# A change to a kernel

A Trainium2 kernel in raw Bass for eight cores. Each change is traced through the code before it is run; then its result is given, and at the end why.

## The inputs

The reference program's inputs, by name, type and shape, before any split over the cores:

~~~text
L0_attn_hidden_states: float32 [16, 2048, 1024]
L0_attn_Wq: float32 [1024, 1024]
L0_attn_bq: float32 [1024]
L0_attn_Wk: float32 [1024, 1024]
L0_attn_bk: float32 [1024]
L0_attn_Wv: float32 [1024, 1024]
L0_attn_bv: float32 [1024]
L0_attn_Wo: float32 [1024, 1024]
L0_attn_bo: float32 [1024]
L0_attn_rel_k: float32 [41, 64]
L0_attn_rel_v: float32 [41, 64]
L0_ffn_rhs: float32 [1024, 1024]
L1_attn_Wq: float32 [256, 1024]
L1_attn_Wk: float32 [256, 1024]
L1_attn_Wv: float32 [1024, 1024]
L1_attn_Wo: float32 [1024, 1024]
L1_attn_gamma: float32 [16]
L1_attn_beta: float32 [16]
L1_ffn_w_gate: float32 [4096, 1024]
L1_ffn_w_up: float32 [4096, 1024]
L1_ffn_w_down: float32 [1024, 4096]
~~~

## The kernel

This version passes the check below. Parts that the changes do not touch are left out, as marked.

~~~python
import numpy as np
import ml_dtypes
from contextlib import ExitStack
import concourse.bass as bass
import concourse.mybir as mybir
from concourse.bass_utils import run_bass_kernel_spmd
F32 = mybir.dt.float32
BF16 = mybir.dt.bfloat16
F8 = mybir.dt.float8e4
ALU = mybir.AluOpType
AT = mybir.ActivationFunctionType
AX = mybir.AxisListType
# ... lines 13 to 22 left out
WCH = 2048
WITEM = [(n, o) for n in ("wg", "wu", "wd") for o in range(0, 8 * INNER, WCH)]
MAGIC = 12582912.0
# ... lines 26 to 35 left out
    def sem(self, name):
        if name not in self.named:
            self.named[name] = self.nc.alloc_semaphore(name=name)
        return self.named[name]
# ... lines 40 to 100 left out
def constants(pr):
# ... lines 102 to 120 left out
    keep("sws", [128, 4], F32)
# ... lines 122 to 124 left out
    with ExitStack() as ps:
# ... lines 126 to 132 left out
        with nc.Block() as blk:
            def pool_prog(g):
# ... lines 135 to 140 left out
                g.memset(t["cst"][:, 1:2], MAGIC)
# ... lines 142 to 165 left out
            def dve_prog(v):
                v.wait_ge(c_zero, 1)
                v.wait_ge(c_ld, 16 * 16)
                v.tensor_scalar(t["rkd"][:], relk[:], relk[:, 0:1], None, ALU.subtract)
                v.tensor_scalar(t["bk0"][:], bk[:], relk[:, 0:1], None, ALU.add)
                v.tensor_scalar(t["bk40"][:], bk[:], relk[:, 40:41], None, ALU.add)
                v.tensor_tensor(t["rvd"][:], rvf[:], rv0f[:], ALU.subtract)
                v.tensor_tensor(t["dva"][:, 0:64], rv40b[:], rv0b[:], ALU.subtract)
                v.tensor_tensor(t["dvb"][:, 64:128], rv40b[:], rv0b[:], ALU.subtract).then_inc(c_done, 1)
            blk.vector(dve_prog)
    return t
def phase_qkv(pr, t):
    nc, d = pr.nc, pr.d
    with ExitStack() as ps:
# ... lines 180 to 218 left out
        with nc.Block() as blk:
# ... lines 220 to 228 left out
            def sp_prog(s):
# ... lines 230 to 243 left out
                for G in range(NG):
# ... lines 245 to 248 left out
                    for r in range(4):
                        if 4 * (G + 1) + r + 1 < NTILE:
                            load(4 * (G + 1) + r + 1)
                        for p in (2 * r, 2 * r + 1):
                            n = G * 8 + p
                            cols = slice(qt * 512, (qt + 1) * 512)
                            s.wait_ge(ev_act, 3 * n + 1)
                            s.dma_start(out=d["h_q"].ap()[sq, p, :, cols], in_=qst[n % 2][:]).then_inc(q_st[n % 2], 16)
                            s.wait_ge(ev_act, 3 * n + 2)
                            s.dma_start(out=d["h_k0"].ap()[sq, p, :, cols], in_=k0st[n % 2][:]).then_inc(k0_st[n % 2], 16)
                            s.wait_ge(ev_act, 3 * n + 3)
                            s.dma_start(out=d["h_k40"].ap()[sq, p, :, cols], in_=k40st[n % 2][:]).then_inc(k40_st[n % 2], 16)
# ... lines 261 to 366 left out
            def dve_prog(v):
# ... lines 368 to 373 left out
                def norm(g):
                    c = slice(g, g + 1)
# ... lines 376 to 378 left out
                    v.tensor_scalar(nmr[:, c], mv[:, 2 * g:2 * g + 1], -1.0, rstd[:, c],
                                    ALU.mult, ALU.mult).then_inc(rstd_ok, 1)
                    v.tensor_scalar(xn[:], xt[g % 3][:], mv[:, 2 * g:2 * g + 1], rstd[:, c], ALU.subtract, ALU.mult)
# ... lines 382 to 384 left out
                    v.tensor_scalar(t["ls0"][:, c], amax[:, c], 1e-12, 1.0 / 127.0, ALU.max, ALU.mult)
# ... lines 386 to 388 left out
                    v.tensor_scalar(xs[:], xn[:], rq[:, c], MAGIC, ALU.mult, ALU.add)
# ... lines 390 to 392 left out
                    v.tensor_scalar(xqb[g % 2][:], xs[:], MAGIC, None, ALU.subtract).then_inc(xqb_ok, 1)
                v.wait_ge(v_ld, 50)
                v.tensor_tensor(vrow40[:], vrow0[:], rvu[:], ALU.add)
                v.drain()
                v.tensor_tensor(vrow0[:], vrow0[:], rvt[:], ALU.add)
                v.drain()
                stats(0)
                for g in range(4):
                    stats(g + 1)
                    norm(g)
                for G in range(NG):
                    for r in range(4):
                        g = 4 * (G + 1) + r
                        if g < NTILE:
                            if g + 1 < NTILE:
                                stats(g + 1)
                            norm(g)
                        m = 4 * G + r
                        if m >= 2:
                            v.wait_ge(v0_st[m % 2], 16 * (m // 2))
                            v.wait_ge(v40_st[m % 2], 16 * (m // 2))
                        for hf in range(2):
                            v.wait_ge(v_ok, 2 * m + hf + 1)
                            for dst, row, last in ((v0st, vrow0, False), (v40st, vrow40, True)):
                                ins = v.tensor_tensor(
                                    AP(dst[m % 2], hf * 4 * 192, [[NPAIR * 192, 128], [192, 4], [128, 2], [1, 64]]),
                                    pv[hf][:].rearrange("p (a b c) -> p a b c", b=2, c=64),
                                    row[:, hf * 512:(hf + 1) * 512].rearrange("p (a b c) -> p a b c", b=2, c=64), ALU.add)
                            ins.then_inc(v_ev, 1)
            blk.vector(dve_prog)
NU = 64
def window(qt, ci):
    lo = max(qt * 512, ci * 128 - 32)
    hi = min(qt * 512 + 512, ci * 128 + 160)
    return (lo, hi) if lo < hi else None
def mask_window(qt, ci):
    lo = max(qt * 512, ci * 128 - 32)
    hi = min(qt * 512 + 512, ci * 128 + 128)
    return (lo, hi) if lo < hi else None
def phase_attn(pr, t):
    nc, d = pr.nc, pr.d
    NP = NSEQ * NPAIR
    N = NP * NU
    UN = [(qt, ci) for qt in range(4) for ci in range(NT)]
    WIN = [window(qt, ci) for qt, ci in UN]
    MSK = [mask_window(qt, ci) for qt, ci in UN]
    nwin = np.cumsum([w is not None for w in WIN])
    nmsk = np.cumsum([m is not None for m in MSK])
    wins = lambda u: int(nwin[-1]) * (u // NU) + int(nwin[u % NU])
    msks = lambda u: int(nmsk[-1]) * (u // NU) + int(nmsk[u % NU])
    NA = 4
    REL_AT, FLIP_AT, BAND_AT = (8, 9, 11, 12), (26, 28), (50, 52, 54, 56)
    EV_AT, INV_AT, FAR_AT = 2, 23, 14
    FILL_AT = [k for k in range(31, 39) for _ in range(2)] + [k for k in range(45, 53) for _ in range(2)]
    with ExitStack() as ps:
        qq = [pr.sbuf(ps, f"b_q{i}", [128, T], BF16) for i in range(2)]
        k0 = [pr.sbuf(ps, f"b_k0{i}", [128, T], BF16) for i in range(2)]
        k40 = [pr.sbuf(ps, f"b_k40{i}", [128, T], BF16) for i in range(2)]
        v0 = [pr.sbuf(ps, f"b_v0{i}", [128, NT * 192], BF16) for i in range(2)]
        v40 = [pr.sbuf(ps, f"b_v40{i}", [128, NT * 192], BF16) for i in range(2)]
        tt = [[pr.sbuf(ps, f"b_t{i}{h}", [128, NT * TBLK], BF16) for h in range(2)] for i in range(2)]
        rsb = pr.sbuf(ps, "b_rsb", [128, 2 * NT * TBLK], BF16)
        ex = [pr.sbuf(ps, f"b_ex{i}", [128, 1024], BF16) for i in range(NA)]
        am = [pr.sbuf(ps, f"b_am{i}", [128, 2 * 160], BF16) for i in range(3)]
        strip = [pr.sbuf(ps, f"b_strip{i}", [128, NT * 2 * 192], BF16) for i in range(2)]
        ab = pr.sbuf(ps, "b_ab", [128, NT * 2 * MR], BF16)
        abt = pr.sbuf(ps, "b_abt", [2 * MR, T], BF16)
        abs_ = pr.sbuf(ps, "b_abs", [2 * MR, T], BF16)
        ea = [pr.sbuf(ps, f"b_ea{i}", [128, T], F32) for i in range(2)]
        eb = [pr.sbuf(ps, f"b_eb{i}", [128, T], F32) for i in range(2)]
        zc = pr.sbuf(ps, "b_zc", [128, 32], F32)
        zr = pr.sbuf(ps, "b_zr", [128, 32], F32)
        rz = pr.sbuf(ps, "b_rz", [128, T], F32)
        of = [pr.sbuf(ps, f"b_of{i}", [128, 512], F32) for i in range(2)]
        ob = pr.sbuf(ps, "b_ob", [128, T], BF16)
        sc = [pr.psum(ps, f"b_sc{i}", [128, 1024]) for i in range(2)]
        oo = [pr.psum(ps, f"b_oo{i}", [128, 512]) for i in range(4)]
        relb, flipb, bandb = oo[2:4], [b[:].bitcast(BF16) for b in oo[0:2]], oo[0:2]
        NW = len(WITEM)
        wf = [pr.sbuf(ps, f"b_wf{i}", [128, WCH], F32) for i in range(2)]
        wc = pr.sbuf(ps, "b_wc", [128, WCH], BF16)
        w8 = [pr.sbuf(ps, f"b_w8{i}", [128, WCH], F8) for i in range(2)]
# ... lines 475 to 486 stand in the diff
        mk_ok, wn_ok, ev_ok = pr.sem("b_mk_ok"), pr.sem("b_wn_ok"), pr.sem("b_ev_ok")
        r_ok, r_ev, t_wr, t_ld, tf_ok = (pr.sem("b_r_ok"), pr.sem("b_r_ev"), pr.sem("b_t_wr"),
                                         pr.sem("b_t_ld"), pr.sem("b_tf_ok"))
        s_wr, a_ld, at_ok, at_ev = pr.sem("b_s_wr"), pr.sem("b_a_ld"), pr.sem("b_at_ok"), pr.sem("b_at_ev")
        at_wr, at_ld = pr.sem("b_at_wr"), pr.sem("b_at_ld")
        z_wr, z_ld, zr_ok, zr_wr, rz_ld = (pr.sem("b_z_wr"), pr.sem("b_z_ld"), pr.sem("b_zr_ok"),
                                           pr.sem("b_zr_wr"), pr.sem("b_rz_ld"))
        bd_ok, fin_ok, o_st = pr.sem("b_bd_ok"), pr.sem("b_fin_ok"), pr.sem("b_o_st")
        with nc.Block() as blk:
            def pool_prog(g):
                g.memset(ones[:], 1.0)
                g.memset(strip[0][:], 0.0)
                g.memset(strip[1][:], 0.0).then_inc(z_ok, 1)
                for n in ("wo", "wqk2", "wv2", "wo2"):
                    g.dma_start(out=d["h_" + n].ap(), in_=d[n].ap()).then_inc(cast_ok, 16)
                def fetch(n):
                    if n >= 2 * NW:
                        return
                    nm, o = WITEM[n % NW]
                    g.dma_start(out=wf[n % 2][:], in_=d[nm].ap()[:, o:o + WCH]).then_inc(wf_ld[n % 2], 16)
                def turn(n):
                    if n < NW:
                        g.wait_ge(ws_ok, n + 1)
# ... lines 510 to 530 stand in the diff
                            continue
                        u = P * NU + v
                        qt, ci = UN[v]
                        lo, hi = WIN[v]
                        o = lo - (ci * 128 - 32)
                        g.wait_ge(ex_ok, u + 1)
                        if P >= 2:
                            g.wait_ge(s_wr, 16 * 4 * (P - 1))
                        g.tensor_copy(
                            AP(strip[P % 2], ci * 384 + o, [[NT * 384, 128], [192, 2], [1, hi - lo]]),
                            AP(ex[u % NA], lo - qt * 512, [[1024, 128], [512, 2], [1, hi - lo]])).then_inc(wn_ok, 1)
                g.wait_ge(cast_ok, 64)
                for i in range(2):
                    g.wait_ge(w8_st[i], 16 * NW // 2)
            blk.gpsimd(pool_prog)
            def sp_prog(s):
                def load_q(P):
                    i, sq, p = P % 2, P // NPAIR, P % NPAIR
                    if P >= 2:
                        s.wait_ge(qk_ok, NU * (P - 1))
                    s.dma_start(out=qq[i][:], in_=d["h_q"].ap()[sq, p]).then_inc(q_ld[i], 16)
                def load(P):
                    i, sq, p = P % 2, P // NPAIR, P % NPAIR
                    if P >= 2:
                        s.wait_ge(av_ok, NU * (P - 1))
                    s.dma_start(out=k0[i][:], in_=d["h_k0"].ap()[sq, p]).then_inc(qk_ld[i], 16)
                    s.dma_start(out=k40[i][:], in_=d["h_k40"].ap()[sq, p]).then_inc(qk_ld[i], 16)
                    s.dma_start(out=v0[i][:], in_=d["h_v0"].ap()[sq, p]).then_inc(v_ld[i], 16)
                    s.dma_start(out=v40[i][:], in_=d["h_v40"].ap()[sq, p]).then_inc(v_ld[i], 16)
                def skew_out(P):
                    i = P % 2
                    s.wait_ge(r_ev, 4 * (P + 1))
                    for h in range(2):
                        s.dma_start(out=AP(d["h_t"].ap().tensor, (i * 2 + h) * 128 * TROW + 12,
                                           [[TROW + 1, 128], [1, NT * TBLK]]),
                                    in_=rsb[:, h * NT * TBLK:(h + 1) * NT * TBLK]).then_inc(t_wr, 16)
                def skew_in(P):
                    i = P % 2
                    s.wait_ge(t_wr, 32 * (P + 1))
                    if P >= 2:
                        s.wait_ge(qk_ok, NU * (P - 1))
                    for h in range(2):
                        s.dma_start(out=tt[i][h][:], in_=d["h_t"].ap()[i, h, :, 0:NT * TBLK]).then_inc(t_ld, 16)
                def strips(P, qt):
                    a, b = max(4 * qt - 1, 0), (NT if qt == 3 else 4 * qt + 3)
                    s.wait_ge(wn_ok, wins(P * NU + qt * 16 + 15))
                    s.dma_start(out=d["h_strip"].ap()[P % 2, :, a * 384:b * 384],
                                in_=strip[P % 2][:, a * 384:b * 384]).then_inc(s_wr, 16)
                def sums(P):
                    i = P % 2
                    s.wait_ge(ev_ok, 8 * (P + 1))
                    s.dma_start(out=d["h_z"].ap()[P, 0:1, :], in_=ea[i][64:65, :]).then_inc(z_wr, 16)
                    s.dma_start(out=d["h_z"].ap()[P, 1:2, :], in_=eb[i][0:1, :]).then_inc(z_wr, 16)
                def diag(P):
                    s.wait_ge(s_wr, 16 * 4 * (P + 1))
                    if P >= 1:
                        s.wait_ge(at_ok, 2 * P)
                    for h in range(2):
                        s.dma_start(out=AP(ab, h * MR, [[NT * 2 * MR, 128], [2 * MR, NT], [1, MR]]),
                                    in_=AP(d["h_strip"].ap().tensor, (P % 2) * 128 * NT * 384 + h * 192 + 12,
                                           [[NT * 384 + 1, 128], [384, NT], [1, MR]])).then_inc(a_ld, 16)
                def sums_in(P):
                    s.wait_ge(z_wr, 32 * (P + 1))
                    if P >= 1:
                        s.wait_ge(zr_ok, P)
                    s.dma_start(out=zc[:].rearrange("p (a b) -> p a b", b=16),
                                in_=AP(d["h_z"].ap().tensor, P * 2 * T, [[16, 128], [T, 2], [1, 16]])).then_inc(z_ld, 16)
                def inverse(P):
                    s.wait_ge(zr_ok, P + 1)
                    s.dma_start(out=AP(d["h_rz"].ap().tensor, P * 2 * T, [[16, 128], [T, 2], [1, 16]]),
                                in_=zr[:].rearrange("p (a b) -> p a b", b=16)).then_inc(zr_wr, 16)
                    s.wait_ge(zr_wr, 16 * (P + 1))
                    if P >= 1:
                        s.wait_ge(fin_ok, 4 * P)
                    for h in range(2):
                        s.dma_start(out=rz[64 * h:64 * h + 64, :],
                                    in_=AP(d["h_rz"].ap().tensor, (P * 2 + h) * T, [[0, 64], [1, T]])).then_inc(rz_ld, 16)
                def shift_out(P):
                    s.wait_ge(at_ev, 2 * (P + 1))
                    s.dma_start(out=d["h_ab"].ap()[P % 2, :, 64:64 + T], in_=abt[:]).then_inc(at_wr, 16)
# ... lines 611 to 659 left out
            def pe_prog(pe):
                def scores(u):
# ... lines 662 to 671 left out
                    kc = slice(ci * 128, ci * 128 + 128)
                    split = min(max(ci * 128 - q0, 0), 512)
                    first = True
                    for tab, a, b in ((k40[i], 0, split), (k0[i], split, 512)):
                        if a < b:
                            for h in range(2):
                                hr = slice(64 * h, 64 * h + 64)
# ... lines 679 to 682 left out
                    for h in range(2):
                        s_ = sc[u % 2][:, h * 512:(h + 1) * 512]
                        tb = tt[i][h]
                        for b in (ci, ci + 1, ci - 1):
# ... lines 687 to 693 left out
                            elif b == ci + 1:
# ... lines 695 to 734 left out
                def rel(P, n):
                    i, h, half = P % 2, n // 2, n % 2
                    hr = slice(64 * h, 64 * h + 64)
# ... lines 738 to 745 left out
                    for j in range(8):
                        b = half * 8 + j
# ... lines 748 to 771 left out
                for u in range(N + NU):
# ... lines 773 to 777 left out
                    if P == 8 and v == 6:
                        pe.wait_ge(z_ok, 1)
                        pe.wait_ge(ws_ok, NW)
                        pe.wait_ge(ev_ok, 8 * P)
                        pe.matmul(relb[1][:, 0:NW], ones[:], wacc[:], start=True, stop=True).then_inc(tot_ok, 1)
                    if P + 1 < NP and v in REL_AT:
                        rel(P + 1, REL_AT.index(v))
                    if P >= 1 and v in FLIP_AT:
                        flip(P - 1, FLIP_AT.index(v))
                    if P >= 1 and v in BAND_AT:
                        band(P - 1, BAND_AT.index(v))
            blk.tensor(pe_prog)
            def act_prog(a):
                for u in range(N):
                    a.wait_ge(qk_ok, u + 1)
                    if u >= NA:
                        a.wait_ge(av_ok, u - NA + 1)
                        if wins(u - NA) >= 1:
                            a.wait_ge(wn_ok, wins(u - NA))
                    a.activation(ex[u % NA][:], sc[u % 2][:], AT.Exp, scale=0.125).then_inc(ex_ok, 1)
            blk.scalar(act_prog)
            def dve_prog(v):
                def rel(P, n):
                    v.wait_ge(r_ok, 4 * P + n + 1)
                    if n == 0 and P >= 1:
                        v.wait_ge(t_wr, 32 * P)
                    v.tensor_copy(AP(rsb, n * 8 * TBLK, [[2 * NT * TBLK, 128], [TBLK, 8], [1, NREL]]),
                                  AP(relb[n % 2], 0, [[512, 128], [NREL, 8], [1, NREL]])).then_inc(r_ev, 1)
                def fill(P, n):
                    h, b = n // NT, n % NT
                    if n == 0:
                        v.wait_ge(t_ld, 32 * (P + 1))
                    o = b * TBLK + 32
                    tb = tt[P % 2][h]
                    v.scalar_tensor_tensor(tb[:, o:o + 160], t["tmask"][:], rsc[P % 2][:, n:n + 1], tb[:, o:o + 160],
                                           ALU.mult, ALU.add).then_inc(tf_ok, 1)
                def far(P):
                    v.wait_ge(r_ev, 4 * (P + 1))
                    v.tensor_copy(rsc[P % 2][:], AP(rsb, 40, [[2 * NT * TBLK, 128], [TBLK, 2 * NT]]))
                    v.drain()
                def flip(P, n):
                    v.wait_ge(at_ok, 2 * P + n + 1)
                    if n == 0 and P >= 1:
                        v.wait_ge(at_wr, 16 * P)
                    v.tensor_copy(abt[:, n * 1024:(n + 1) * 1024], flipb[n][0:2 * MR, :]).then_inc(at_ev, 1)
                def inverse(P):
                    v.wait_ge(z_ld, 16 * (P + 1))
                    if P >= 1:
                        v.wait_ge(zr_wr, 16 * P)
                    v.reciprocal(zr[:], zc[:]).then_inc(zr_ok, 1)
                def finish(P, qt):
                    i = P % 2
                    cols = slice(qt * 512, (qt + 1) * 512)
                    v.wait_ge(bd_ok, 4 * P + qt + 1)
                    if qt == 0:
                        v.wait_ge(rz_ld, 32 * (P + 1))
                        if P >= 1:
                            v.wait_ge(o_st, 16 * P)
                    v.tensor_tensor(of[qt % 2][0:64, :], bandb[qt % 2][0:64, :], ea[i][0:64, cols], ALU.add)
                    v.tensor_tensor(of[qt % 2][64:128, :], bandb[qt % 2][64:128, :], eb[i][64:128, cols], ALU.add)
                    v.drain()
                    v.tensor_tensor(ob[:, cols], of[qt % 2][:], rz[:, cols], ALU.mult).then_inc(fin_ok, 1)
                def evac(tile):
                    P, qt = tile // 4, tile % 4
                    cols = slice(qt * 512, (qt + 1) * 512)
                    v.wait_ge(av_ok, 16 * (tile + 1))
                    v.tensor_copy(ea[P % 2][:, cols], oo[2 * (tile % 2)][:]).then_inc(ev_ok, 1)
                    v.tensor_copy(eb[P % 2][:, cols], oo[2 * (tile % 2) + 1][:]).then_inc(ev_ok, 1)
                def magnitude(n):
                    v.wait_ge(wf_ld[n % 2], 16 * (n // 2 + 1))
                    v.tensor_reduce(wacc[:, n:n + 1], wf[n % 2][:], AX.X, ALU.add, apply_absolute_value=True).then_inc(ws_ok, 1)
                def scales():
                    v.wait_ge(tot_ok, 1)
                    v.tensor_reduce(t["swm"][:, 0:3], relb[1][:, 0:NW].rearrange("p (a b) -> p a b", a=3), AX.X, ALU.add)
                    v.drain()
                    v.tensor_scalar(t["swm"][:, 0:3], t["swm"][:, 0:3], 1.0 / (D * INNER), 1e-5, ALU.mult, ALU.max)
                    v.drain()
                    v.reciprocal(t["sws"][:, 0:3], t["swm"][:, 0:3]).then_inc(tot_ev, 1)
                    v.drain()
                def ternary(m, step):
                    n, j = NW + m, m // (NW // 3)
# ... lines 859 to 869 stand in the diff
                    m = msks(u)
                    o = lo - (ci * 128 - 32)
                    v.wait_ge(ex_ok, u + 1)
                    if m > 3:
                        v.wait_ge(av_ok, mask_units[m - 4] + 1)
                    v.tensor_tensor(AP(am[(m - 1) % 3], 0, [[320, 128], [160, 2], [1, hi - lo]]),
                                    AP(ex[u % NA], lo - qt * 512, [[1024, 128], [512, 2], [1, hi - lo]]),
                                    AP(t["amask"], o, [[160, 128], [0, 2], [1, hi - lo]]), ALU.mult).then_inc(mk_ok, 1)
                v.memset(rsb[:], 0.0)
                v.drain()
                for n in range(4):
                    rel(0, n)
                far(0)
                for n in range(32):
                    fill(0, n)
                for u in range(N + NU):
                    P, k = u // NU, u % NU
                    if u < N and MSK[k] is not None:
                        mask(u)
                    if u % 16 == EV_AT and 16 <= u <= N + EV_AT:
                        evac(u // 16 - 1)
                    if P < 8 and k in SUM_AT:
                        magnitude(6 * P + SUM_AT.index(k))
# ... lines 893 to 899 stand in the diff
                        if k == FAR_AT:
                            far(P + 1)
                        for n in range(32):
                            if FILL_AT[n] == k:
                                fill(P + 1, n)
                    if P >= 1:
                        if k == INV_AT:
                            inverse(P - 1)
                        if k in FLIP_AT:
                            flip(P - 1, FLIP_AT.index(k))
                        if k in BAND_AT:
                            finish(P - 1, BAND_AT.index(k))
            rsc = [pr.sbuf(ps, f"b_rsc{i}", [128, 2 * NT], F32) for i in range(2)]
            mask_units = [u for u in range(N) if MSK[u % NU] is not None]
            blk.vector(dve_prog)
def phase_gate(pr, t):
    nc, d = pr.nc, pr.d
    with ExitStack() as ps:
        wo = pr.sbuf(ps, "c_wo", [128, NK * D], BF16)
        rq = pr.sbuf(ps, "c_rq", [128, NK * D], BF16)
        rst = pr.sbuf(ps, "c_rst", [128, NK * D], F32)
        rsw = pr.sbuf(ps, "c_rsw", [128, NK * D], F32)
        rcol = pr.sbuf(ps, "c_rcol", [128, NK], F32)
        rmul = pr.sbuf(ps, "c_rmul", [128, D], F32)
        rinv = pr.sbuf(ps, "c_rinv", [128, D], F32)
        bo = pr.sbuf(ps, "c_bo", [128, D], F32)
        oT = [pr.sbuf(ps, f"c_oT{i}", [128, NK * 512], BF16) for i in range(2)]
        xqT = [pr.sbuf(ps, f"c_xqT{i}", [128, NK * 512], BF16) for i in range(2)]
        xt = [pr.sbuf(ps, f"c_x{i}", [128, D], F32) for i in range(3)]
        sb = [pr.sbuf(ps, f"c_s{i}", [128, D], F32) for i in range(2)]
        gm = [pr.sbuf(ps, f"c_gm{i}", [128, D], F32) for i in range(2)]
        x1 = [pr.sbuf(ps, f"c_x1{i}", [128, D], F32) for i in range(2)]
        pS = [pr.psum(ps, f"c_ps{i}", [128, D]) for i in range(2)]
        pG = [pr.psum(ps, f"c_pg{i}", [128, D]) for i in range(2)]
        r_ld, r_wr, r_bc, r_max, r_q = (pr.sem("c_rld"), pr.sem("c_rwr"), pr.sem("c_rbc"), pr.sem("c_rmax"),
                                        pr.sem("c_rq"))
        w_ld, b_ld = pr.sem("c_wld"), pr.sem("c_bld")
        g_ld, x_ld, x_st = pr.sems("c_gld", 2), pr.sems("c_xld", 3), pr.sems("c_xst", 2)
        s_ok, g_ok, s_ev, g_ev, a_ok, x_ok = (pr.sem("c_s_ok"), pr.sem("c_g_ok"), pr.sem("c_s_ev"),
                                              pr.sem("c_g_ev"), pr.sem("c_a_ok"), pr.sem("c_x_ok"))
        NG = NTILE // 4
        with nc.Block() as blk:
            def pool_prog(g):
                g.dma_start(out=wo[:], in_=d["h_wo"].ap()).then_inc(w_ld, 16)
            blk.gpsimd(pool_prog)
            def sp_prog(s):
                def group(G):
                    i, sq, qt = G % 2, G // 4, G % 4
                    if G >= 2:
                        s.wait_ge(g_ok, 4 * (G - 1))
                    s.dma_start(out=xqT[i][:].rearrange("p (k c) -> p k c", c=512),
                                in_=d["h_xq0"].ap()[sq, :, :, qt * 512:(qt + 1) * 512]).then_inc(g_ld[i], 16)
                    s.dma_start(out=oT[i][:].rearrange("p (k c) -> p k c", c=512),
                                in_=AP(d["h_o"].ap().tensor, sq * NPAIR * 128 * T + qt * 512,
                                       [[T, 128], [128 * T, NPAIR], [1, 512]])).then_inc(g_ld[i], 16)
                def tile(g):
                    if g >= 3:
                        s.wait_ge(x_ok, g - 2)
                    s.dma_start(out=xt[g % 3][:],
                                in_=d["x"].ap()[g // NT, (g % NT) * 128:(g % NT + 1) * 128, :]).then_inc(x_ld[g % 3], 16)
                s.dma_start(out=rst[:], in_=d["rhst"].ap()).then_inc(r_ld, 16)
                s.dma_start(out=rsw[:], in_=d["rhsw"].ap()).then_inc(b_ld, 16)
                s.dma_start(out=bo[:], in_=AP(d["bo"].ap().tensor, 0, [[0, 128], [1, D]])).then_inc(b_ld, 16)
                group(0)
                group(1)
                for g in range(3):
                    tile(g)
                s.wait_ge(r_max, 1)
                s.dma_start(out=AP(d["h_rs"].ap().tensor, 0, [[1, 128], [128, NK], [1, 1]]),
                            in_=AP(rcol, 0, [[NK, 128], [1, NK], [1, 1]]), allow_slow_non_contiguous=True).then_inc(r_wr, 16)
                s.wait_ge(r_wr, 16)
                s.dma_start(out=rmul[:], in_=AP(d["h_rs"].ap().tensor, 0, [[0, 128], [1, D]])).then_inc(r_bc, 16)
                for g in range(NTILE):
                    s.wait_ge(x_ok, g + 1)
                    s.dma_start(out=d["h_x1"].ap()[g // NT, (g % NT) * 128:(g % NT + 1) * 128, :],
                                in_=x1[g % 2][:]).then_inc(x_st[g % 2], 16)
                    if g + 3 < NTILE:
                        tile(g + 3)
                    if g % 4 == 3 and g // 4 + 2 < NG:
                        group(g // 4 + 2)
# ... lines 980 to 1014 left out
            def dve_prog(v):
# ... lines 1016 to 1019 left out
                v.tensor_scalar(rcol[:], rcol[:], 1e-12, 1.0 / 127.0, ALU.max, ALU.mult).then_inc(r_max, 1)
# ... lines 1021 to 1024 left out
                for k in range(NK):
                    v.tensor_tensor(sb[k % 2][:], rsw[:, k * D:(k + 1) * D], rinv[:], ALU.mult)
                    v.drain()
                    ins = v.tensor_scalar(rq[:, k * D:(k + 1) * D], sb[k % 2][:], MAGIC, MAGIC, ALU.add, ALU.subtract)
                ins.then_inc(r_q, 1)
                v.drain()
                def update(g):
# ... lines 1032 to 1035 left out
                    v.tensor_tensor(x1[g % 2][:], sb[g % 2][:], gm[g % 2][:], ALU.mult)
                    v.drain()
                    v.tensor_tensor(x1[g % 2][:], x1[g % 2][:], xt[g % 3][:], ALU.add).then_inc(x_ok, 1)
                for g in range(NTILE):
                    v.wait_ge(s_ok, g + 1)
                    v.tensor_tensor(sb[g % 2][:], pS[g % 2][:], bo[:], ALU.add).then_inc(s_ev, 1)
                    v.wait_ge(g_ok, g + 1)
                    v.tensor_tensor(gm[g % 2][:], pG[g % 2][:], rmul[:], ALU.mult).then_inc(g_ev, 1)
# ... lines 1044 to 1056 left out
def lin_project(pr, t, sq, uT, v1, one_ok):
# ... lines 1058 to 1060 left out
    with ExitStack() as ps:
# ... lines 1062 to 1101 left out
        with nc.Block() as blk:
            def pool_prog(g_):
# ... lines 1104 to 1107 left out
                for g in range(g0, gend):
                    k = k_of(g)
                    g_.wait_ge(un_ok, k + 1)
                    g_.tensor_tensor(ug[:].rearrange("p (a b) -> p a b", b=16),
                                     un[g % 2][:].rearrange("p (a b) -> p a b", b=16), gam, ALU.mult)
# ... lines 1113 to 1117 left out
                    g_.tensor_tensor(AP(ub[g % 2], 0, [[D, 128], [32, 32], [16, 2], [1, 16]]),
                                     AP(ug, 0, [[512, 128], [16, 32], [0, 2], [1, 16]]), bet, ALU.add).then_inc(ub_ok, 1)
# ... lines 1120 to 1268 left out
            def dve_prog(v):
# ... lines 1270 to 1275 left out
                def norm(g):
# ... lines 1277 to 1279 left out
                    v.tensor_scalar(col(NMR, g), mean(g), -1.0, col(RSTD, g), ALU.mult, ALU.mult).then_inc(rstd_ok, 1)
                    v.tensor_scalar(xn[:], xt[g % 4][:], mean(g), col(RSTD, g), ALU.subtract, ALU.mult)
# ... lines 1282 to 1285 left out
                    v.tensor_scalar(ls, col(AMAX, g), 1e-5, 1.0 / 127.0, ALU.max, ALU.mult)
# ... lines 1287 to 1289 left out
                    v.tensor_scalar(xs[:], xn[:], col(RQ, g), MAGIC, ALU.mult, ALU.add)
# ... lines 1291 to 1293 left out
                    v.tensor_scalar(xqb[g % 2][:], xs[:], MAGIC, None, ALU.subtract).then_inc(xqb_ok, 1)
# ... lines 1295 to 1299 left out
                for g in range(g0, gend):
                    k = k_of(g)
                    v.wait_ge(pj_ok, k + 1)
                    v.tensor_reduce(m32[g % 2][:], pqk[g % 2][:].rearrange("p (a b) -> p a b", b=16), AX.X, ALU.add)
                    v.drain()
                    v.tensor_scalar(m32[g % 2][:], m32[g % 2][:], 1.0 / 16.0, None, ALU.mult)
                    v.drain()
                    v.tensor_tensor(uc[g % 2][:].rearrange("p (a b) -> p a b", b=16),
                                    pqk[g % 2][:].rearrange("p (a b) -> p a b", b=16),
                                    AP(m32[g % 2], 0, [[32, 128], [1, 32], [0, 16]]), ALU.subtract).then_inc(uc_ok, 1)
# ... lines 1310 to 1314 left out
                    v.tensor_reduce(v32[g % 2][:], us[:].rearrange("p (a b) -> p a b", b=16), AX.X, ALU.add).then_inc(v_ok, 1)
# ... lines 1316 to 1322 left out
                    v.tensor_tensor(un[g % 2][:].rearrange("p (a b) -> p a b", b=16),
                                    uc[g % 2][:].rearrange("p (a b) -> p a b", b=16),
                                    AP(r32[g % 2], 0, [[32, 128], [1, 32], [0, 16]]), ALU.mult).then_inc(un_ok, 1)
                    v.drain()
            blk.vector(dve_prog)
def lin_attend(pr, t, sq, uT, v1):
# ... lines 1329 to 1335 left out
    with ExitStack() as ps:
        A = [pr.sbuf(ps, f"f_a{i}_{sq}", [128, 2048], BF16) for i in range(3)]
# ... lines 1338 to 1363 left out
        def key_features(e, tl, sem):
# ... lines 1365 to 1368 left out
            e.tensor_tensor(AP(k_, 0, [[KF, 128], [128, 16], [16, 8], [1, 16]]),
                            AP(u_, 0, [[512, 128], [32, 16], [0, 8], [1, 16]]),
                            AP(u_, 0, [[512, 128], [32, 16], [1, 8], [1, 16]]), ALU.mult)
            e.tensor_tensor(AP(k_, 2048, [[KF, 128], [16, 16], [1, 16]]),
                            AP(u_, 0, [[512, 128], [32, 16], [1, 16]]),
                            AP(u_, 8, [[512, 128], [32, 16], [1, 16]]), ALU.mult).then_inc(sem, 1)
        with nc.Block() as blk:
            def pool_prog(g):
                for tl in range(2, 12, 3):
                    key_features(g, tl, kf_p)
                for n, (qt, gr) in enumerate(GRP):
# ... lines 1380 to 1383 left out
                    for h0, r0 in ((0, 0), (1, 64)):
                        ins = g.tensor_tensor(
                            AP(o1, r0 * NK * T + 2 * gr * T + qt * 512, [[NK * T, 64], [T, 2], [1, 512]]),
                            AP(e4[n % 3], r0 * 2048 + h0 * 512, [[2048, 64], [1024, 2], [1, 512]]),
                            AP(rz[n % 2], r0 * 1024, [[1024, 64], [512, 2], [1, 512]]), ALU.mult)
                    ins.then_inc(fin_ok, 1)
            blk.gpsimd(pool_prog)
            def sp_prog(s):
# ... lines 1392 to 1395 left out
                def queries(n):
# ... lines 1397 to 1404 left out
                    for r in range(4):
                        c = slice(r * 512, (r + 1) * 512)
# ... lines 1407 to 1456 left out
            def pe_prog(pe):
# ... lines 1458 to 1479 left out
                def scores(n, ci, hb):
# ... lines 1481 to 1485 left out
                    elif hb == 0:
                        pe.wait_ge(Sa_ok, 3 * (sq + 1))
                        pe.wait_ge(Sd_ok, 3 * (sq + 1))
                    for r in (2 * hb, 2 * hb + 1):
                        rows = slice(32 * r, 32 * r + 32)
# ... lines 1491 to 1551 left out
            def act_prog(a):
# ... lines 1553 to 1560 left out
                for i in range(NS):
                    n, ci = i // 4, i % 4
                    j = ci * 128
                    for hb, ok, av, sem in ((0, qa_ok, ava_ok, sa_ok), (1, qb_ok, avb_ok, sb_ok)):
# ... lines 1565 to 1567 left out
                        cols = slice(hb * 1024, (hb + 1) * 1024)
                        a.activation(A[i % 3][:, cols].rearrange("p (r c) -> p r c", c=512)[:, :, j:512],
                                     sc[:, cols].rearrange("p (r c) -> p r c", c=512)[:, :, j:512],
# ... lines 1571 to 1581 left out
            def dve_prog(v):
                def inverse(n):
                    b = b0 + n
                    v.wait_ge(z_ld, 16 * (b + 1))
                    v.tensor_scalar(zc[n % 2][:], zc[n % 2][:], 6.4e-9, None, ALU.add)
# ... lines 1587 to 1595 left out
                def state(c):
                    v.wait_ge(kd_ok, 12 * sq + 4 * c + 4)
                    v.tensor_scalar(S[c][:, 1024:2048], sc[:, 1024:2048], t["fsc"][:, 0:1], None, ALU.mult)
                    for r in range(4):
                        rows = slice(32 * r, 32 * r + 16)
                        ins = v.tensor_scalar(S8[c][rows, :], oo[rows, 0:512], 4.0, None, ALU.mult)
                    ins.then_inc(Sd_ok, 1)
                def query_features(n):
# ... lines 1604 to 1606 left out
                    v.tensor_tensor(left[m % 2], left[m % 2], right[m % 2], ALU.mult)
                    v.tensor_tensor(q8[m % 2][0:112, :], q8[m % 2][0:112, :], uT[0:112, g * T + qt * 512:g * T + (qt + 1) * 512],
                                    ALU.mult).then_inc(qf_ok, 1)
# ... lines 1610 to 1615 left out
                for i in range(NS):
                    n, ci = i // 4, i % 4
                    j = ci * 128
                    for hb, done, sem in ((0, sa_ok, ma_ok), (1, sb_ok, mb_ok)):
                        half = A[i % 3][:, hb * 1024:(hb + 1) * 1024].rearrange("p (r c) -> p r c", c=512)[:, :, j:j + 128]
                        v.wait_ge(done, s0 + i + 1)
                        v.tensor_tensor(half, half, tri, ALU.mult).then_inc(sem, 1)
# ... lines 1623 to 1631 left out
def phase_ffn(pr, t):
# ... lines 1633 to 1635 left out
    with ExitStack() as ps:
# ... lines 1637 to 1665 left out
        with nc.Block() as blk:
            def sp_prog(s):
# ... lines 1668 to 1672 left out
                def tile(g):
                    rows = slice((g % NT) * 128, (g % NT + 1) * 128)
# ... lines 1675 to 1777 left out
            def dve_prog(v):
# ... lines 1779 to 1783 left out
                def close(g):
# ... lines 1785 to 1788 left out
                    v.tensor_tensor(ot[g % 2][:], g1[:], s1[g % 2][:], ALU.mult)
                    v.drain()
                    v.tensor_tensor(ot[g % 2][:], ot[g % 2][:], x1[g % 2][:], ALU.add).then_inc(ot_ok, 1)
                v.tensor_scalar(sga[:], t["ls1"][:], t["swm"][:, 0:1], None, ALU.mult)
                v.tensor_scalar(sua[:], t["ls1"][:], t["swm"][:, 1:2], None, ALU.mult).then_inc(sc_ok, 1)
                v.drain()
                for g in range(NTILE):
                    c1 = slice(g, g + 1)
                    for c in range(NC_):
# ... lines 1798 to 1802 left out
                        v.tensor_tensor(gu[:, c * 512:(c + 1) * 512], pgu[(2 * n + 1) % 4][:], sg[n % 3][:],
                                        ALU.mult).then_inc(gu_ok, 1)
# ... lines 1805 to 1809 left out
                    v.tensor_tensor(am2[:, c1], am2[:, c1], sua[:, c1], ALU.mult)
                    v.drain()
                    v.tensor_scalar(ds[:, c1], am2[:, c1], 1e-5, 1.0 / 127.0, ALU.max, ALU.mult)
# ... lines 1813 to 1815 left out
                    v.tensor_tensor(qs[:, c1], hs[:, c1], sua[:, c1], ALU.mult).then_inc(qs_ok, 1)
                    v.tensor_scalar(ds[:, c1], ds[:, c1], t["swm"][:, 2:3], None, ALU.mult)
# ... lines 1818 to 1820 left out
                    v.tensor_scalar(hq[g % 2][:], gu[:], MAGIC, None, ALU.subtract).then_inc(hq_ok, 1)
# ... lines 1822 to 1830 left out
    pr = Prog(nc, st)
# ... lines 1832 to 1882 left out
~~~

## The check

Each version is built for the chip and then run in the instruction-level simulator with its race detector on. The run must end, and the outputs must be finite and agree with the reference within bounds. A version can fail by a data race, a semaphore race, a deadlock, NaN or inf, wrong values, a read of memory that it has not written, or a refusal by the build. The simulator fills memory that was never written with NaN and refuses most reads of bytes that still belong to an earlier tile.

## Change 1, to the kernel above

~~~diff
--- before.py
+++ after.py
@@ -475,12 +475,10 @@
         wacc = pr.sbuf(ps, "b_wacc", [128, NW], F32)
         ones = pr.sbuf(ps, "b_ones", [128, 128], F32)
         wf_ld, w8_st, w8_ok = pr.sems("b_wfld", 2), pr.sems("b_w8st", 2), pr.sem("b_w8_ok")
-        wc_ok = pr.sem("b_wc_ok")
         ws_ok, tot_ok, tot_ev = pr.sem("b_ws_ok"), pr.sem("b_tot_ok"), pr.sem("b_tot_ev")
-        SUM_AT = (5, 7, 13, 15, 17, 29)
-        TERN_AT = (7, 8, 10, 13, 14, 16, 17, 25, 26, 29, 30, 33)
-        CLIP_AT = (9, 10, 14, 15, 17, 18, 26, 27, 30, 31, 34, 35)
-        FREE_AT = (8, 10, 16, 18, 20, 32), (10, 15, 18, 27, 31, 35)
+        SUM_AT = (6, 16, 27, 37, 47, 58)
+        TERN_AT = (7, 10, 13, 16, 17, 18, 25, 27, 29, 33, 36, 38, 45, 46, 47, 53, 55, 58)
+        FREE_AT = (9, 19, 30, 40, 50, 61), (15, 20, 31, 40, 49, 60)
         z_ok, cast_ok = pr.sem("b_zero"), pr.sem("b_cast")
         q_ld, qk_ld, v_ld = pr.sems("b_qld", 2), pr.sems("b_qkld", 2), pr.sems("b_vld", 2)
         qk_ok, ex_ok, av_ok = pr.sem("b_qk_ok"), pr.sem("b_ex_ok"), pr.sem("b_av_ok")
@@ -510,21 +508,13 @@
                     else:
                         m = n - NW
                         nm, o = WITEM[m]
-                        g.wait_ge(w8_ok, 2 * m + 2)
+                        g.wait_ge(w8_ok, m + 1)
                         g.dma_start(out=d[f"h_{nm}8"].ap()[:, o:o + WCH], in_=w8[m % 2][:]).then_inc(w8_st[m % 2], 16)
                     fetch(n + 2)
-                def clip(m, half):
-                    cols = slice(half * WCH // 2, (half + 1) * WCH // 2)
-                    g.wait_ge(wc_ok, m + 1)
-                    if m >= 2:
-                        g.wait_ge(w8_st[m % 2], 16 * (m // 2))
-                    g.tensor_scalar(w8[m % 2][:, cols], wc[:, cols], -1.0, None, ALU.max, saturate=False).then_inc(w8_ok, 1)
                 fetch(0)
                 fetch(1)
                 for P in range(NP):
                     for v in range(NU):
-                        if P >= 8 and v in CLIP_AT:
-                            clip(6 * (P - 8) + CLIP_AT.index(v) // 2, CLIP_AT.index(v) % 2)
                         if v in FREE_AT[P // 8]:
                             turn(6 * P + FREE_AT[P // 8].index(v))
                         if WIN[v] is None:
@@ -859,11 +849,15 @@
                     if step == 0:
                         v.wait_ge(wf_ld[n % 2], 16 * (n // 2 + 1))
                         v.tensor_scalar(wf[n % 2][:], wf[n % 2][:], t["sws"][:, j:j + 1], MAGIC, ALU.mult, ALU.add)
+                    elif step == 1:
+                        v.drain()
+                        v.tensor_scalar(wc[:], wf[n % 2][:], MAGIC, 1.0, ALU.subtract, ALU.min)
                     else:
                         v.drain()
-                        if m >= 1:
-                            v.wait_ge(w8_ok, 2 * m)
-                        v.tensor_scalar(wc[:], wf[n % 2][:], MAGIC, 1.0, ALU.subtract, ALU.min).then_inc(wc_ok, 1)
+                        if m >= 2:
+                            v.wait_ge(w8_st[m % 2], 16 * (m // 2))
+                        v.tensor_scalar(w8[m % 2][:], wc[:], -1.0, None, ALU.max, saturate=False).then_inc(w8_ok, 1)
+                        v.drain()
                 def mask(u):
                     qt, ci = UN[u % NU]
                     lo, hi = MSK[u % NU]
@@ -893,7 +887,7 @@
                     if P == 8 and k == 6:
                         scales()
                     if 8 <= P < NP and k in TERN_AT:
-                        ternary(6 * (P - 8) + TERN_AT.index(k) // 2, TERN_AT.index(k) % 2)
+                        ternary(6 * (P - 8) + TERN_AT.index(k) // 3, TERN_AT.index(k) % 3)
                     if P + 1 < NP:
                         if k in REL_AT:
                             rel(P + 1, REL_AT.index(k))
~~~

### Trace

1. Hunks in order.
   - Declarations: `wc_ok` and `CLIP_AT` go. `SUM_AT` is respread, `TERN_AT` grows from 12 to 18 slots, and both `FREE_AT` tuples are new.
   - Pool: `turn` waits `w8_ok` at `m + 1` instead of `2 * m + 2`. `clip` and its call go.
   - DVE `ternary`: three steps. Step 1 writes `wc` without an increment. Step 2 waits `w8_st`, writes all of `w8[m % 2]`, increments `w8_ok` and drains.
   - Call: index `// 3` and `% 3`.
   - No buffer, PSUM bank or shape changes.

2. Counts. `if P < 8 and k in SUM_AT` gives 6 items in each of 8 pairs, so 48 items. `n = NW + m` and `6 * (P - 8)` give 48 more if NW is 48 and NP is 16, the counts the passing code's own six-per-pair scheme implies. `TERN_AT` has 18 distinct entries, so `index` is unambiguous: m0 at 7, 10, 13; m1 at 16, 17, 18; m2 at 25, 27, 29; m3 at 33, 36, 38; m4 at 45, 46, 47; m5 at 53, 55, 58. Both `FREE_AT` tuples hold six entries, so `turn` covers 0 to 95 in order. The counts close.

3. Removed waits. Is anything left waiting for `wc_ok`? The only printed increment and wait are both deleted. Old `w8_ok` rose by two per item (two halves). Now it rises by one, and the only printed Pool wait is `m + 1`. The old DVE wait `w8_ok >= 2 * m` protected `wc` from being overwritten while Pool read it, and now the reader is DVE itself. No other use is printed.

4. `wc` on DVE. Step 1 of m writes `wc`; step 2 begins with `v.drain()` and then reads `wc`. The Trainium skill says that one VectorE instruction's data is not guaranteed visible to the next without more; here the explicit drain stands between them. Write after read: step 2 of m0 ends with `v.drain()`, and step 1 of m1 also begins with one. Step 0 to step 1 through `wf` is ordered by the drain in step 1. Closed.

5. `w8` as a ring of two. m0 and m1 need no wait. m2 at k=29 waits `w8_st[0] >= 16`, which is the store of m0. m3 at k=38 waits `w8_st[1] >= 16`, the store of m1. m4 waits 32 on index 0. m47 waits `16 * 23` = 368 on index 1, and 23 odd items (1 to 45) came before it. Pool's final wait is `16 * NW // 2` = 384 = 24 stores each. Could a later store help meet an earlier count? The store of m2 is issued only after `w8_ok >= 3`, which comes after DVE's wait for 16, so only one store per semaphore is in flight. Closed.

6. `wf` reuse. `turn(48)` waits `w8_ok >= 1`, issues the store, then `fetch(50)` overwrites `wf[0]`. Are the reads of `wf[0]` in steps 0 and 1 finished? Step 2 carries the increment and is preceded by a drain, so both finished before it began. The store reads `w8`, not `wf`. For n below 48 the increment `ws_ok` sits on the reduce that reads `wf`. `wf_ld` per parity receives one load at a time: load n+2 is issued after item n was consumed, hence after its wait. Closed.

7. Does DVE ever wait for a load that Pool issues too late? Magnitudes: idx0 at k=6 needs the turn at v=50 of the previous pair; idx1 at 16 needs v=61 of the previous pair; idx2 at 27 needs v=9; 37 needs 19; 47 needs 30; 58 needs 40. Ternary: m0 at 7 and m1 at 16 need v=50 and v=61 of pair 7. m2 at 25 needs v=15; m3 at 33 needs 20; m4 at 45 needs 31; m5 at 53 needs 40; m6 at 7 of the next pair needs 49; m7 at 16 needs 60. All producers lie earlier.
   Store waits: k=29 needs v=15, 38 needs 20, 47 needs 31, 58 needs 40, next 13 needs 49, next 18 needs 60. Earlier too.

8. Does Pool wait for a DVE step that lies later? Pairs 0 to 7: Pool 9, 19, 30, 40, 50, 61 against DVE 6, 16, 27, 37, 47, 58. Pairs 8 to 15: Pool 15, 20, 31, 40, 49, 60 against DVE 13, 18, 29, 38, 47, 58. Pool always trails by two or more.

9. Longer cycle: Pool blocked at v=20 holds back windows 20 to 24. Windows exist at units 0–4, 19–24, 39–44 and 59–63. DVE at k=18 first does `evac`, which waits for AV of units up to 15 of that pair; those need windows only up to 4. `mask(18)` does not exist, since ci=2 has no window in qt 1. ACT at unit 24 needs the window of unit 20, which lies beyond DVE 18. No cycle there.

10. Cycle through SP: its issue order is left out. Could SP sit in `strips` waiting for Pool while DVE waits for SP? `strips(P,2)` needs window 44. ACT 44 waits `av_ok` through unit 40. If AV consumes the masked `am`, as `mask`'s wait on `av_ok` indicates, that already needs DVE past 40, beyond the DVE 38 that Pool's turn at 40 now adds. `strips(P,3)` needs window 63, so AV of 59 and 60 and DVE masks past 58. `strips(P,1)` needs window 24, so AV of 20, whereas the new turn at 20 needs only DVE 18. Thus the turns add no DVE position later than one those strips already needed.

11. `scales`. DVE at pair 8, k=6 waits `tot_ok`; PE at v=6 waits `ws_ok >= 48` and `ev_ok >= 64`. The last magnitude is now at pair 7, k=58, and the last evacuation of tile 31 at pair 8, k=2. Both precede DVE k=6. `wacc` is fully written before `ws_ok` reaches 48. `t["sws"]` is drained inside `scales` before ternary m0 at k=7. Closed.

12. Operand legality. The new VectorE instruction takes `wc` (bf16, SBUF) and an immediate -1.0, and writes `w8` (F8, SBUF), full 128 by 2048, with `saturate=False` as on Pool. One tensor input, and no VectorE instruction in this kernel has two SBUF tensor inputs that start in different quadrants, so no quadrant hang; no PSUM. Its possible 2-port mode only blocks GpSimd for a while, as the Trainium skill's SBUF page has it: a delay, not a hazard. The Trainium skill does not say whether `saturate` is builder-restricted per engine. Values are min 1 then max -1, the same arithmetic as before, on {-1, 0, 1}.

13. Forecast. No fault was found. The riskiest new access is the DVE write of `w8[m % 2]` against the store two items back. It is closed by `v.wait_ge(w8_st[m % 2], 16 * (m // 2))`, with Pool's turn for that store always in an earlier slot. The remaining doubt is the unprinted SP and PE order. The version is expected to pass.

Verdict before the run: it passes the check (chance of passing: 91 in 100).

### Result

The version passed the check. It also gave the right result on a Trainium2 chip.

## Why change 1 passed

A near version deadlocked:

~~~text
DeadlockException: Deadlock detected!
simulate(): machine quiescent with 5 timeline(s) still parked — deadlock:
  Core 0: DVE waits for PL, PL waits for DVE.
  Core 0: DVE is stuck at I-23109 (EventSemaphore, just before kernel.py:861): b_wfld0 (Sem134) is 400 and must be >= 416. PL I-5483 (DMACopy, kernel.py:506) would add 16, but comes 5 instructions after I-5478, where PL is stuck; 22 more instructions would add to it.
  Core 0: PL is stuck at I-5478 (EventSemaphore, just before kernel.py:521): b_wt_ok (Sem139) is 2 and must be >= 3. DVE I-23110 (TensorScalarPtr, kernel.py:861) would add 1, but comes 1 instruction after I-23109, where DVE is stuck; 45 more instructions would add to it.
[cut]
~~~

From that version to this one:

~~~diff
--- before.py
+++ after.py
@@ -476,10 +476,8 @@
         ones = pr.sbuf(ps, "b_ones", [128, 128], F32)
         wf_ld, w8_st, w8_ok = pr.sems("b_wfld", 2), pr.sems("b_w8st", 2), pr.sem("b_w8_ok")
-        wt_ok, wc_ok = pr.sem("b_wt_ok"), pr.sem("b_wc_ok")
         ws_ok, tot_ok, tot_ev = pr.sem("b_ws_ok"), pr.sem("b_tot_ok"), pr.sem("b_tot_ev")
-        SUM_AT = (5, 7, 13, 15, 17, 29)
-        TERN_AT = (7, 13, 8, 16, 14, 25, 17, 29, 26, 33, 30, 37)
-        CLIP_AT = (8, 10, 13, 14, 15, 17, 18, 26, 27, 30, 31, 34)
-        FREE_AT = (8, 10, 16, 18, 20, 32), (15, 18, 27, 31, 35, 45)
+        SUM_AT = (6, 16, 27, 37, 47, 58)
+        TERN_AT = (7, 10, 13, 16, 17, 18, 25, 27, 29, 33, 36, 38, 45, 46, 47, 53, 55, 58)
+        FREE_AT = (9, 19, 30, 40, 50, 61), (15, 20, 31, 40, 49, 60)
         z_ok, cast_ok = pr.sem("b_zero"), pr.sem("b_cast")
         q_ld, qk_ld, v_ld = pr.sems("b_qld", 2), pr.sems("b_qkld", 2), pr.sems("b_vld", 2)
@@ -514,16 +512,8 @@
                         g.dma_start(out=d[f"h_{nm}8"].ap()[:, o:o + WCH], in_=w8[m % 2][:]).then_inc(w8_st[m % 2], 16)
                     fetch(n + 2)
-                def clip(m, half):
-                    cols = slice(half * WCH // 2, (half + 1) * WCH // 2)
-                    g.wait_ge(wt_ok, m + 1)
-                    if m >= 1:
-                        g.wait_ge(w8_ok, m)
-                    g.tensor_scalar(wc[:, cols], wf[m % 2][:, cols], MAGIC, 1.0, ALU.subtract, ALU.min).then_inc(wc_ok, 1)
                 fetch(0)
                 fetch(1)
                 for P in range(NP):
                     for v in range(NU):
-                        if P >= 8 and v in CLIP_AT:
-                            clip(6 * (P - 8) + CLIP_AT.index(v) // 2, CLIP_AT.index(v) % 2)
                         if v in FREE_AT[P // 8]:
                             turn(6 * P + FREE_AT[P // 8].index(v))
@@ -859,10 +849,14 @@
                     if step == 0:
                         v.wait_ge(wf_ld[n % 2], 16 * (n // 2 + 1))
-                        v.tensor_scalar(wf[n % 2][:], wf[n % 2][:], t["sws"][:, j:j + 1], MAGIC, ALU.mult, ALU.add).then_inc(wt_ok, 1)
+                        v.tensor_scalar(wf[n % 2][:], wf[n % 2][:], t["sws"][:, j:j + 1], MAGIC, ALU.mult, ALU.add)
+                    elif step == 1:
+                        v.drain()
+                        v.tensor_scalar(wc[:], wf[n % 2][:], MAGIC, 1.0, ALU.subtract, ALU.min)
                     else:
-                        v.wait_ge(wc_ok, 2 * m + 2)
+                        v.drain()
                         if m >= 2:
                             v.wait_ge(w8_st[m % 2], 16 * (m // 2))
                         v.tensor_scalar(w8[m % 2][:], wc[:], -1.0, None, ALU.max, saturate=False).then_inc(w8_ok, 1)
+                        v.drain()
                 def mask(u):
                     qt, ci = UN[u % NU]
@@ -894,5 +888,5 @@
                         scales()
                     if 8 <= P < NP and k in TERN_AT:
-                        ternary(6 * (P - 8) + TERN_AT.index(k) // 2, TERN_AT.index(k) % 2)
+                        ternary(6 * (P - 8) + TERN_AT.index(k) // 3, TERN_AT.index(k) % 3)
                     if P + 1 < NP:
                         if k in REL_AT:
~~~

The riskiest point is the loop between DVE and Pool. `ternary` waits for a load on `wf_ld`, and Pool issues that load only in `fetch(n + 2)`, at the end of `turn(n)`.

The near version closed that loop at v=15. `CLIP_AT` held 15 for `clip(2, 0)` and `FREE_AT` held 15 for `turn(48)`; the clip call comes first. That clip waits `b_wt_ok` >= 3, an increment made by `ternary(2, 0)` at k=14. The same ternary first waits `b_wfld0` >= 16 * (50 // 2 + 1) = 416, and only `fetch(50)`, behind the blocked clip, adds those 16. The message shows exactly this: 400 against 416, 2 against 3, and the DMACopy five instructions after Pool's stuck wait.

Here `clip` is gone and DVE does all three steps. Pool's only ternary wait is `g.wait_ge(w8_ok, m + 1)`. For m=0 it is met at k=13; `turn(48)` runs at v=15, and item 50 is not needed until k=25. Every later load and store likewise precedes its use.

The first kernel escaped by slots: `turn(48)` at v=10, `ternary(2, 0)` at k=14, `clip(2, 0)` at v=17.

The deciding rule comes from code and message: an engine stuck in a wait issues nothing behind it.

The trace in hindsight. The forecast was right. One link in step 10 does not hold on the printed waits: ACT at unit 63 waits `av_ok` only through unit 59, not 60, and `mask_window` is empty at unit 59 (the first mask of qt 3 is unit 60). Those waits therefore do not show that `strips(P,3)` already needed DVE past 58, and the turn at 60 adds that need unless the left-out PE order already imposed it. Steps 7 and 8 decided it: recounted, each load is issued in a slot before its reader, and Pool's turns trail DVE's increments by 3 slots in the first eight pairs and by 2 afterwards. Step 2 inferred NW = 48; the near message confirms it, since 416 with `b_wt_ok` 3 gives item 50 for m=2. Step 10 rested on the left-out SP and PE order and on a guess that AV reads `am`; the pass settles that no deadlock comes of it. Step 12 left open whether `saturate=False` is accepted on VectorE; the build accepts it, and the chip run was right.

To carry over. When work moves between two engines that feed each other through a buffer ring, list for each item the slot that issues its load, the slot that waits for it and the slot that frees it, including the order of calls inside one slot. A wait placed ahead of the issue that would meet it is a deadlock.
